# Adjacency unit re-cut from 256 rows × 16 column chunks to 512 rows × 8 column chunks, with the turn, sign, load and diagonal steps rewritten to match

A Trainium2 kernel in raw Bass, reviewed for correctness before it was run.

## The reference

~~~python
import numpy as np
import jax
import jax.numpy as jnp
def _softmax(x, axis=-1):
    return jax.nn.softmax(x, axis=axis)
def _gelu(x):
    return jax.nn.gelu(x, approximate=True)
def _silu(x):
    return jax.nn.silu(x)
def _sigmoid(x):
    return jax.nn.sigmoid(x)
def _layernorm(x, axis=-1, eps=1e-05):
    m = jnp.mean(x, axis=axis, keepdims=True)
    v = jnp.var(x, axis=axis, keepdims=True)
    return (x - m) / jnp.sqrt(v + eps)
def _scatter_add(tgt, idx, src, axis=0):
    return tgt.at[idx].add(src)
def _segment_sum(src, seg, n):
    return jax.ops.segment_sum(src, seg, n)
kernel_name = 'mk_adj_resnorm_d2_adj_r2_09e47f'
def setup_inputs(seed: int=0):
    np.random.seed(seed)
    _w = jnp.asarray
    def _rec_inputs():
        import jax
        import jax.numpy as jnp
        _gk = jax.random.key(seed)
        x = 0.5001 + 0.2887 * jax.random.normal(jax.random.fold_in(_gk, 1), (8192, 64), jnp.float32)
        _a = jax.random.bernoulli(jax.random.fold_in(_gk, 2), 0.000488281, (8192, 8192))
        _a = jnp.logical_or(_a, jnp.swapaxes(_a, -1, -2))
        _a = jnp.logical_or(_a, jnp.eye(8192, dtype=bool))
        _af = _a.astype(jnp.float32)
        _af = _af * jax.random.uniform(jax.random.fold_in(_gk, 3), (8192, 8192), jnp.float32, 0.05, 1)
        adj = _af
        return (x, adj)
    x, adj = _rec_inputs()
    def _L0_gnn_setup():
        import jax, jax.numpy as jnp
        import numpy as np
        N = 5000
        DIM = 64
        F_CONST = 1.0
        B_CONST = 0.1
        R_CONST = 0.01
        key = jax.random.key(seed)
        k1, k2 = jax.random.split(key)
        t = jnp.zeros((1,), dtype=jnp.float32)
        x = jax.random.uniform(k1, (N, DIM), dtype=jnp.float32)
        A = jax.random.uniform(k2, (N, N), dtype=jnp.float32)
        return {'t': t, 'x': x, 'A': A}
    _L0_gnn_all = _L0_gnn_setup()
    _L0_gnn_in = {k: v for k, v in _L0_gnn_all.items() if k in ('t',)}
    del _L0_gnn_all
    def _L1_gnn_setup():
        import jax, jax.numpy as jnp
        import numpy as np
        N = 4096
        H = 64
        ALPHA = 0.2
        NEG_INF = -9000000000000000.0
        def gru_cell(x, h, w_ih, w_hh, b_ih, b_hh):
            gi = x @ w_ih.T + b_ih
            gh = h @ w_hh.T + b_hh
            ir, iz, inn = jnp.split(gi, 3, axis=1)
            hr, hz, hn = jnp.split(gh, 3, axis=1)
            r = jax.nn.sigmoid(ir + hr)
            z = jax.nn.sigmoid(iz + hz)
            n = jnp.tanh(inn + r * hn)
            return (1.0 - z) * n + z * h
        def gat(h, node_adj, edge_adj, W, a):
            hw = h @ W
            h_plus = (node_adj > 0).astype(hw.dtype) @ hw
            h_minus = (node_adj < 0).astype(hw.dtype) @ hw
            e_plus = jax.nn.leaky_relu(jnp.concatenate([h_plus, h_minus], axis=1) @ a, ALPHA)
            e_minus = jax.nn.leaky_relu(jnp.concatenate([h_minus, h_plus], axis=1) @ a, ALPHA)
            att = jnp.where(edge_adj > 0, e_plus, NEG_INF)
            att = jnp.where(edge_adj < 0, e_minus, att)
            att = jax.nn.softmax(att, axis=1)
            return att * edge_adj @ hw
        key = jax.random.key(seed)
        ks = jax.random.split(key, 12)
        f32 = jnp.float32
        inp = {'h': jax.random.normal(ks[0], (N, H), f32), 'node_adj': jax.random.normal(ks[1], (N, N), f32), 'edge_adj': jax.random.normal(ks[2], (N, N), f32), 'W_gat': jax.random.normal(ks[3], (H, H), f32) * (1.414 * np.sqrt(6.0 / (2 * H))), 'a_gat': jax.random.normal(ks[4], (2 * H, 1), f32) * (1.414 * np.sqrt(6.0 / (2 * H + 1))), 'w_ih_e': jax.random.normal(ks[5], (3 * H, 2 * H), f32) * 0.01, 'w_hh_e': jax.random.normal(ks[6], (3 * H, H), f32) * 0.01, 'b_ih_e': jnp.zeros((3 * H,), f32), 'b_hh_e': jnp.zeros((3 * H,), f32), 'w_ih_n': jax.random.normal(ks[7], (3 * H, H), f32) * 0.01, 'w_hh_n': jax.random.normal(ks[8], (3 * H, H), f32) * 0.01, 'b_ih_n': jnp.zeros((3 * H,), f32), 'b_hh_n': jnp.zeros((3 * H,), f32)}
        return inp
    _L1_gnn_all = _L1_gnn_setup()
    _L1_gnn_in = {k: v for k, v in _L1_gnn_all.items() if k in ('W_gat', 'a_gat', 'w_ih_e', 'w_hh_e', 'b_ih_e', 'b_hh_e', 'w_ih_n', 'w_hh_n', 'b_ih_n', 'b_hh_n')}
    del _L1_gnn_all
    return {'x': x, 'adj': adj, 'L0_gnn_t': _L0_gnn_in['t'], 'L1_gnn_W_gat': _L1_gnn_in['W_gat'], 'L1_gnn_a_gat': _L1_gnn_in['a_gat'], 'L1_gnn_w_ih_e': _L1_gnn_in['w_ih_e'], 'L1_gnn_w_hh_e': _L1_gnn_in['w_hh_e'], 'L1_gnn_b_ih_e': _L1_gnn_in['b_ih_e'], 'L1_gnn_b_hh_e': _L1_gnn_in['b_hh_e'], 'L1_gnn_w_ih_n': _L1_gnn_in['w_ih_n'], 'L1_gnn_w_hh_n': _L1_gnn_in['w_hh_n'], 'L1_gnn_b_ih_n': _L1_gnn_in['b_ih_n'], 'L1_gnn_b_hh_n': _L1_gnn_in['b_hh_n']}
def reference(x, adj, L0_gnn_t, L1_gnn_W_gat, L1_gnn_a_gat, L1_gnn_w_ih_e, L1_gnn_w_hh_e, L1_gnn_b_ih_e, L1_gnn_b_hh_e, L1_gnn_w_ih_n, L1_gnn_w_hh_n, L1_gnn_b_ih_n, L1_gnn_b_hh_n):
    import jax
    import jax.numpy as jnp
    def _L0_gnn_ref(t, x, A):
        import jax, jax.numpy as jnp
        import numpy as np
        N = 5000
        DIM = 64
        F_CONST = 1.0
        B_CONST = 0.1
        R_CONST = 0.01
        Ax = A @ x
        outer = R_CONST * jnp.sum(x * Ax, axis=1, keepdims=True)
        return F_CONST - B_CONST * x - outer
    def _L1_gnn_ref(h, node_adj, edge_adj, W_gat, a_gat, w_ih_e, w_hh_e, b_ih_e, b_hh_e, w_ih_n, w_hh_n, b_ih_n, b_hh_n):
        import jax, jax.numpy as jnp
        import numpy as np
        N = 4096
        H = 64
        ALPHA = 0.2
        NEG_INF = -9000000000000000.0
        def gru_cell(x, h, w_ih, w_hh, b_ih, b_hh):
            gi = x @ w_ih.T + b_ih
            gh = h @ w_hh.T + b_hh
            ir, iz, inn = jnp.split(gi, 3, axis=1)
            hr, hz, hn = jnp.split(gh, 3, axis=1)
            r = jax.nn.sigmoid(ir + hr)
            z = jax.nn.sigmoid(iz + hz)
            n = jnp.tanh(inn + r * hn)
            return (1.0 - z) * n + z * h
        def gat(h, node_adj, edge_adj, W, a):
            hw = h @ W
            h_plus = (node_adj > 0).astype(hw.dtype) @ hw
            h_minus = (node_adj < 0).astype(hw.dtype) @ hw
            e_plus = jax.nn.leaky_relu(jnp.concatenate([h_plus, h_minus], axis=1) @ a, ALPHA)
            e_minus = jax.nn.leaky_relu(jnp.concatenate([h_minus, h_plus], axis=1) @ a, ALPHA)
            att = jnp.where(edge_adj > 0, e_plus, NEG_INF)
            att = jnp.where(edge_adj < 0, e_minus, att)
            att = jax.nn.softmax(att, axis=1)
            return att * edge_adj @ hw
        d_node = jnp.diag(node_adj)
        d_edge = jnp.diag(edge_adj)
        A_node = node_adj - jnp.diag(d_node)
        A_edge = edge_adj - jnp.diag(d_edge)
        node_support = jnp.concatenate([(A_node > 0).astype(h.dtype) @ h, (A_node < 0).astype(h.dtype) @ h], axis=1)
        edge_output = gru_cell(node_support, h, w_ih_e, w_hh_e, b_ih_e, b_hh_e)
        edge_support = gat(h, A_node, A_edge, W_gat, a_gat)
        node_output = gru_cell(edge_support, h, w_ih_n, w_hh_n, b_ih_n, b_hh_n)
        return d_edge[:, None] * edge_output + d_node[:, None] * node_output
    x = _layernorm(x + _L0_gnn_ref(L0_gnn_t, x, adj), axis=-1)
    x = _layernorm(x + _L1_gnn_ref(x, adj, adj, L1_gnn_W_gat, L1_gnn_a_gat, L1_gnn_w_ih_e, L1_gnn_w_hh_e, L1_gnn_b_ih_e, L1_gnn_b_hh_e, L1_gnn_w_ih_n, L1_gnn_w_hh_n, L1_gnn_b_ih_n, L1_gnn_b_hh_n), axis=-1)
    return x
_drawn_inputs = setup_inputs
def setup_inputs(seed=0):
    import zlib
    import numpy as np
    out = dict(_drawn_inputs(seed))
    spreads = {'L1_gnn_b_ih_e': (0.0, 0.36),
     'L1_gnn_b_hh_e': (0.0, 0.701),
     'L1_gnn_b_ih_n': (0.0, 0.4),
     'L1_gnn_b_hh_n': (0.0, 0.697)}
    factors = {'L1_gnn_W_gat': 6.741,
     'L1_gnn_w_hh_e': 6.071,
     'L1_gnn_w_ih_n': 6.818,
     'L1_gnn_w_hh_n': 6.075}
    for name, (base, spread) in spreads.items():
        noise = np.random.default_rng([zlib.crc32(name.encode()), seed]).standard_normal(out[name].shape)
        drawn = base * np.exp(spread * noise) if base else spread * noise
        out[name] = jnp.asarray(drawn.astype(out[name].dtype))
    for name, factor in factors.items():
        out[name] = (out[name] * factor).astype(out[name].dtype)
    return out
~~~

## The kernel before

This version passed the check below.

Parts that the change does not touch are left out, as marked.

~~~python
from contextlib import ExitStack
import concourse.bass as bass
from concourse import mybir
P = 128
Q = 32
G = P // Q
BANK = 512
D = 64
EPS = 1e-5
ALPHA = 0.2
NEG_INF = -9000000000000000.0
F_CONST, B_CONST, R_CONST = 1.0, 0.1, 0.01
ALU = mybir.AluOpType
ACT = mybir.ActivationFunctionType
F32 = mybir.dt.float32
BF16 = mybir.dt.bfloat16
F32R = mybir.dt.float32r
U32 = mybir.dt.uint32
I32 = mybir.dt.int32
AX = mybir.AxisListType.X
def carry(eng, s_carry):
    eng.sem_inc(s_carry, 1)
class Chain:
    def __init__(self, eng, sem, base=0):
        self.eng, self.sem, self.base, self.n = eng, sem, base, 0
    def after(self, ins):
        self.n += 1
        ins.then_inc(self.sem, 1)
        self.eng.wait_ge(self.sem, self.base + self.n)
def build_gnn(nc, x, adj, w_gat, a_gat, w_ih_e, w_hh_e, b_ih_e, b_hh_e, w_ih_n, w_hh_n, b_ih_n, b_hh_n, out):
    N = adj.shape[0]
    GQ = N // G
    C = GQ // Q
    NB = N // P
    assert N % 8192 == 0 and x.shape[1] == D
    STRIP = 4 * BANK
    SPT = N // STRIP
    RING = 8
    TPB = RING // SPT
    LNG = 8
    GROUPS = C // LNG
    GC = C // 2
    XG = C // 4
    K = N // BANK
    UC = 16
    SLOTS = 4
    HC = 4
    RH = BANK // Q // 2
    U = 2 * (C // UC)
    MS = 4
    H = 2 * U
    RB = BANK // Q
    scratch = nc.dram_tensor("h_rows", (N, D), F32, kind="Internal").ap()
    stack = ExitStack()
    def sem(name):
        return stack.enter_context(nc.semaphore(name))
    def keep(name, shape, dt):
        return stack.enter_context(nc.sbuf_tensor(name, shape, dt))
    with stack:
        hk = keep("hk", [P, C, D], F32)
        parts = keep("parts", [P, C, 2, D], F32R)
        ring = keep("ring", [P, RING, STRIP], F32)
        at = keep("at", [P, 4, HC, BANK], F32)
        mask = keep("mask", [P, MS, HC, BANK], F32R)
        final = keep("final", [P, 8, BANK], F32)
        ps = stack.enter_context(nc.psum_tensor("ps", [P, 8, BANK], F32))
        ones = keep("ones", [P, P], F32R)
# ... lines 68 to 82 left out
        bhn = keep("bhn", [P, 1], F32)
        not_diag = keep("not_diag", [P, K + U // 2 - 1, Q], F32)
        power = keep("power", [P, LNG], F32)
        keep_x = keep("keep_x", [P, 1], F32)
# ... lines 87 to 134 left out
def one_pass(nc, b):
# ... lines 136 to 139 left out
    with nc.Block() as block:
# ... lines 141 to 149 left out
        def _(act):
            first.scalar(act)
            fast.scalar(act)
        @block.tensor
        def _(pe):
            first.tensor(pe)
            fast.tensor(pe)
            pe.wait_ge(b["s_miss"], 3)
            nc.tensor.matmul(b["ps"][0:1, HN, 0:b["K"]], b["one"][:, :], b["seen_k"][:, :], start=True,
                             stop=True).then_inc(b["s_missed"], 1)
        @block.vector
# ... lines 161 to 164 left out
    with nc.Block() as block:
# ... lines 166 to 173 left out
        @block.scalar
        def _(act):
            with act.If(act.value_load(flag[0:1, 0:1], min_val=0, max_val=1) > 0):
                full.scalar(act)
        @block.tensor
        def _(pe):
            with pe.If(pe.value_load(flag[0:1, 0:1], min_val=0, max_val=1) > 0):
                full.tensor(pe)
        @block.vector
        def _(dve):
            with dve.If(dve.value_load(flag[0:1, 0:1], min_val=0, max_val=1) > 0):
                full.vector(dve)
def load_unit(eng, b, prefix, k, v, groups=(0, 1, 2, 3)):
    RH, UC, GQ, slot = b["RH"], b["UC"], b["GQ"], v % b["SLOTS"]
    wide, rows = v // 2, v % 2
    raw = unit_view(b, slot).rearrange("p (f m) -> p f m", f=RH)
    for g in groups:
        eng.dma_start(
            raw[Q * g:Q * g + Q, :, :],
            b["adj"][bass.ds(k * BANK + rows * (RH * Q), RH * Q),
                     GQ * g + UC * Q * wide:GQ * g + UC * Q * (wide + 1)].rearrange(
                "(f ii) m -> ii f m", ii=Q)).then_inc(b["s_raw"][prefix][slot], 16)
def freed(v):
    return 4 * (v // 2) + v % 2 - 5
def unit_view(b, slot):
    return b["ring"][:, 2 * slot:2 * slot + 2, :].rearrange("p r m -> p (r m)")
def pair_view(t, pair):
    at = 2 * (pair % 2)
    return t[:, at:at + 2, :, :].rearrange("p s c i -> p (s c) i")
def h_rows(b, grp):
    return b["scratch"][P * b["LNG"] * grp:P * b["LNG"] * (grp + 1), :]
def wait_half_back(eng, b, half):
    eng.wait_ge(b["s_hk"][half], 16 * (G - half))
    if half == 1:
        eng.wait_ge(b["s_hk_last"], 16)
def store_rows(eng, b, s_ln, grp, stored):
    LNG = b["LNG"]
    eng.wait_ge(s_ln, grp + 1)
    eng.dma_start(h_rows(b, grp).rearrange("(c p) d -> p c d", p=P),
                  b["xn"][:, LNG * grp:LNG * (grp + 1), :]).then_inc(stored, 16)
def rows_back(eng, b, grp, back):
    g, half, GC = grp // 2, grp % 2, b["GC"]
    eng.dma_start(b["hk"][Q * g:Q * g + Q, GC * half:GC * (half + 1), :],
                  h_rows(b, grp).rearrange("(c q) d -> q c d", q=Q)).then_inc(back, 16)
def compare(nc, dve, b, fast):
    K, s_miss = b["K"], b["s_miss"]
    assert BANK * b["N"] < 1 << 24
    dve.wait_ge(fast.s["mask_ready"], K * b["H"])
    dve.wait_ge(b["s_counts"], 4)
    nc.vector.tensor_reduce(b["seen_k"][:, :], b["seen"][:, :].rearrange("p (k h) -> p k h", k=K), AX,
                            ALU.add).then_inc(s_miss, 1)
    nc.vector.tensor_reduce(b["count_k"][:, :], b["count"][:, :].rearrange("p (k e) -> p k e", k=K), AX,
# ... lines 226 to 236 left out
class First:
    SEMS = (
# ... lines 239 to 242 left out
    def __init__(self, nc, b):
# ... lines 244 to 247 left out
        self.UNITS = b["LNG"] * b["SPT"]
    def load_x(self, eng, part):
        b = self.b
        cs = slice(part * b["C"] // 4, (part + 1) * b["C"] // 4)
        eng.dma_start(b["xn"][:, cs, :], b["x"].rearrange("(c p) d -> p c d", p=P)[:, cs, :]).then_inc(self.s_x[part], 16)
    def sync(self, sp):
        nc, b, s = self.nc, self.b, self.s
        N, STRIP, SPT, RING, TPB, C, adj = (b[n] for n in "N STRIP SPT RING TPB C adj".split())
        for part in range(2):
            self.load_x(sp, part)
        def load(tile, strip, slot):
            sp.dma_start(b["ring"][:, slot, :], adj[bass.ds(P * tile, P), STRIP * strip:STRIP * (strip + 1)]
                         ).then_inc(self.s_strip[slot], 16)
        for part in range(4):
            sp.wait_ge(self.s_x[part], 16)
        for slot in range(RING):
            load(slot // SPT, slot % SPT, slot)
# ... lines 265 to 267 left out
        with sp.Fori(1, C // TPB) as body:
            for slot in range(RING):
                sp.wait_ge(s["gram_free"], 2 + (body - 1) * RING + slot + 1)
                carry(sp, b["s_carry"])
                sp.wait_ge(s["signs_summed"], (body - 1) * RING + slot + 1)
                carry(sp, b["s_carry"])
                load(body * TPB + slot // SPT, slot % SPT, slot)
# ... lines 275 to 295 left out
    def gpsimd(self, pool):
        nc, b, s = self.nc, self.b, self.s
        ident, pick, two, power, keep_x, sq, lsum = (b[n] for n in "ident pick two power keep_x sq lsum".split())
        LNG, XG, GC, GROUPS = b["LNG"], b["XG"], b["GC"], b["GROUPS"]
# ... lines 300 to 366 left out
    def scalar(self, act):
        nc, b, s, ps = self.nc, self.b, self.s, self.b["ps"]
        x2, pair, signs, ring, rowsign = (b[n] for n in "x2 pair signs ring rowsign".split())
        LNG, SPT, RING, GROUPS, XG = (b[n] for n in "LNG SPT RING GROUPS XG".split())
        for part in range(2, 4):
            self.load_x(act, part)
        for q in range(XG):
            act.wait_ge(s["xt_transposed"], q + 1)
            nc.scalar.copy(x2[:, BANK * q:BANK * (q + 1)], ps[:, q % 4, :]).then_inc(s["high_ready"], 1)
        def make_pair(tile):
            if tile >= 2:
# ... lines 378 to 380 left out
            to = pair[:, tile % 2, :, :]
            nc.scalar.copy(to[:, 0, :], x2[:, cols].bitcast(F32)).then_inc(s["pair_ready"], 1)
            nc.scalar.copy(to[lo, 1, :], x2[hi, cols].bitcast(F32)).then_inc(s["pair_ready"], 1)
            nc.scalar.copy(to[hi, 1, :], x2[lo, cols].bitcast(F32)).then_inc(s["pair_ready"], 1)
        act.wait_ge(s["low_ready"], XG)
        make_pair(0)
# ... lines 387 to 406 left out
        for unit in range(GROUPS * self.UNITS):
# ... lines 408 to 411 left out
            nc.scalar.activation(signs[:, unit % 2, :], ring[:, unit % RING, :], ACT.Sign,
                                 accum_out=row_signs[:, unit:unit + 1]).then_inc(s["signs_summed"], 1)
            tile = unit // SPT + 1
            if unit % SPT == 1 and tile < GROUPS * LNG:
# ... lines 416 to 425 left out
        act.wait_ge(s["diagonal_loaded"], 16)
        nc.scalar.activation(b["dsign"][:, :], b["dnat"][:, :], ACT.Sign).then_inc(b["s_dsign"], 1)
    def first_unit(self, act, u):
        strips = self.UNITS * self.b["GROUPS"] - self.b["RING"] + 2 * (u + 1)
# ... lines 430 to 438 left out
    def tensor(self, pe):
        nc, b, s, ps = self.nc, self.b, self.s, self.b["ps"]
        ident, xn, wstage, wT, x2, pair = (b[n] for n in "ident xn wstage wT x2 pair".split())
        XG, SPT, TPB, RING, STRIP, C = (b[n] for n in "XG SPT TPB RING STRIP C".split())
# ... lines 443 to 485 left out
    def vector(self, dve):
        nc, b, s, ps = self.nc, self.b, self.s, self.b["ps"]
        x2, ring, bias, brz, bhn = (b[n] for n in "x2 ring bias brz bhn".split())
        RING, GROUPS, XG, C = b["RING"], b["GROUPS"], b["XG"], b["C"]
# ... lines 490 to 505 left out
        AT = {1: self.shift, 5: self.mean, 9: self.variance}
        def group(grp, first):
            chain = None if first else Chain(dve, s["vector_chain"], (grp - 1) * 3)
            for i in range(self.UNITS):
# ... lines 510 to 515 left out
                nc.vector.scalar_tensor_tensor(
                    out=gram, in0=ring[:, i % RING, :], scalar=1.0, in1=gram, op0=ALU.mult, op1=ALU.mult,
                    accum_out=flat[:, bass.ds(unit, 1)]).then_inc(s["gram_free"], 1)
            assert first or chain.n == 3
        group(0, True)
# ... lines 521 to 529 left out
    def count_signs(self, dve, grp):
        nc, b = self.nc, self.b
        at = bass.ds(grp * b["LNG"], b["LNG"])
        dve.wait_ge(self.s["signs_summed"], (grp + 1) * self.UNITS)
        nc.vector.tensor_reduce(b["count"][:, at], b["rowsign"][:, at, :], AX, ALU.add).then_inc(self.s["signs_counted"], 1)
    def shift(self, dve, grp, chain):
        self.outer_sum(dve, grp, chain).then_inc(self.s["row_shift_ready"], 1)
# ... lines 537 to 552 left out
    def last_mean(self, dve):
        nc, b, chain = self.nc, self.b, self.chain
        hg, wide = self.last_group()
        lsum, sq, grp = b["lsum"], b["sq"], b["GROUPS"] - 1
        chain.after(self.outer_sum(dve, grp, chain))
        chain.after(nc.vector.scalar_tensor_tensor(
            out=sq, in0=hg, scalar=1.0 - B_CONST, in1=lsum[:, 1, :].unsqueeze(2).to_broadcast(wide),
            op0=ALU.mult, op1=ALU.add))
        chain.after(nc.vector.tensor_reduce(lsum[:, 0, :], sq, AX, ALU.add))
        chain.after(nc.vector.tensor_scalar(lsum[:, 1, :], lsum[:, 0, :], 1.0 / D, None, ALU.mult))
    def last_variance(self, dve):
        nc, b, chain = self.nc, self.b, self.chain
        hg, wide = self.last_group()
        lsum, sq, grp = b["lsum"], b["sq"], b["GROUPS"] - 1
        chain.after(nc.vector.tensor_tensor(out=hg, in0=sq, in1=lsum[:, 1, :].unsqueeze(2).to_broadcast(wide),
                                            op=ALU.subtract))
        chain.after(nc.vector.tensor_tensor(out=sq, in0=hg, in1=hg, op=ALU.mult))
# ... lines 570 to 574 left out
    def last_rows(self, dve):
        nc, b = self.nc, self.b
        hg, wide = self.last_group()
        dve.wait_ge(self.s["rstd_ready"], 1)
        dve.wait_ge(self.s["signs_counted"], b["GROUPS"])
        nc.vector.tensor_tensor(out=hg, in0=hg, in1=b["lsum"][:, 3, :].unsqueeze(2).to_broadcast(wide),
                                op=ALU.mult).then_inc(self.s["ln_done"], 1)
    def second_low(self, dve):
        nc, b = self.nc, self.b
        for q in (2, 3):
            cs = slice(q * b["C"] // 4, (q + 1) * b["C"] // 4)
            dve.wait_ge(b["s_hi"][1], q - 1)
            nc.vector.tensor_tensor(out=b["parts"][:, cs, 1, :], in0=b["hk"][:, cs, :],
                                    in1=b["parts"][:, cs, 0, :].bitcast(F32), op=ALU.subtract).then_inc(b["s_lo"][1], 1)
def make_not_diag(nc, pool, b):
    shift = b["U"] // 2
    nc.gpsimd.memset(b["not_diag"][:], 1.0).then_inc(b["s_nd"], 1)
    for g in range(G):
        pool.wait_ge(b["s_nd"], g + 1)
        nd = b["not_diag"][Q * g:Q * g + Q, g * shift + shift - 1, :]
        nc.gpsimd.affine_select(out=nd, in_=nd, compare_op=ALU.not_equal, fill=0.0, base=0,
                                pattern=[[-1, Q]], channel_multiplier=1).then_inc(b["s_nd"], 1)
    pool.wait_ge(b["s_nd"], G + 1)
def no_diagonal(nc, pool, b, prefix, k, u):
    U, UC, RH, SLOTS = b["U"], b["UC"], b["RH"], b["SLOTS"]
    start = (u % 2) * RH * Q
    raw = unit_view(b, u % SLOTS)[:, start:start + Q]
    diag = bass.AP(tensor=raw.tensor, offset=raw.offset, ap=[list(raw.ap[0]), [UC * Q + Q, RH], [1, Q]])
    pool.wait_ge(b["s_raw"][prefix][u % SLOTS], (k * (U // SLOTS) + u // SLOTS + 1) * (16 * G))
    carry(pool, b["s_carry"])
    return nc.gpsimd.tensor_tensor(
        out=diag, in0=diag,
        in1=b["not_diag"][:, bass.ds(k + (U // 2 - 1 - u // 2), 1), :].to_broadcast([P, RH, Q]), op=ALU.mult)
ACC_T, ACC_S, ACC_C = 0, 1, 2
R, Z, IN, HN, MISC = 3, 4, 5, 6, 7
class Fast:
    SEMS = (
        "diagonal_out turned mask_ready weighed_done added_done weighed_copied added_low_copied "
        "weighed_summed summed by_row_ready logits_ready exps_ready probabilities_ready "
        "probabilities_spread scaled ht_turned ht_ready gates tanh_r_ready tanh_z_ready h_part_ready "
        "new_input_ready new_ready state_ready turned_back y_read rows_used variance_ready "
        "rstd_ready result_ready stored staged_loaded chain")
    def __init__(self, nc, b, first):
        self.nc, self.b, self.first = nc, b, first
        self.s = {n: b["sem"]("f_" + n) for n in self.SEMS.split()}
        self.N, self.K, self.U, self.H = b["N"], b["K"], b["U"], b["H"]
    def sync(self, sp):
        b, s, U, K = self.b, self.s, self.U, self.K
        slots = b["SLOTS"]
        def store(k):
            sp.wait_ge(s["result_ready"], k + 1)
            sp.dma_start(b["out"][bass.ds(k * BANK, BANK), :].rearrange("(b p) d -> p b d", p=P),
                         b["yo"]).then_inc(s["stored"], 16)
        def block(k, first, old):
            for u in range(slots if first else 0, U):
                sp.wait_ge(s["turned"], k * (2 * U) + freed(u))
                load_unit(sp, b, "f_", k, u, (0, 1))
                if old is not None and u == slots:
                    store(old)
        block(0, True, None)
        block(1, False, None)
        with sp.Fori(2, K) as k:
            block(k, False, k - 2)
        store(K - 2)
        store(K - 1)
        sp.wait_ge(s["stored"], 16 * (K + 1))
    def gpsimd(self, pool):
        nc, b, s = self.nc, self.b, self.s
        def power(k):
            pool.wait_ge(s["variance_ready"], k + 1)
            nc.gpsimd.tensor_tensor(out=b["ls"][:, 3, :], in0=b["ls"][:, 2, :], in1=b["power"][:, 0:4],
                                    op=ALU.pow).then_inc(s["rstd_ready"], 1)
        def rows(k):
            pool.wait_ge(s["rows_used"], k + 1)
            pool.dma_start(b["stage"][:, :, :], b["scratch"][bass.ds(k * BANK, BANK), :].rearrange(
                "(b p) d -> p b d", p=P)).then_inc(s["staged_loaded"], 16)
        def block(k, prev):
            for u in range(self.U):
                no_diagonal(nc, pool, b, "f_", k, u).then_inc(s["diagonal_out"], 1)
                if prev is None and u == 0:
                    self.first.first_low(pool)
                if prev is None and u == 1:
                    pool.wait_ge(b["s_scr_last"], 16)
                    rows_back(pool, b, last, b["s_hk_last"])
                if prev is not None and u == 0:
                    rows(prev)
        last = b["GROUPS"] - 1
        self.first.last_power(pool)
        store_rows(pool, b, self.first.s["ln_done"], last, b["s_scr_last"])
        block(0, None)
        self.first.count_rows(pool)
        pool.wait_ge(b["s_scr"], 16 * last)
        with pool.Fori(1, self.K) as k:
            block(k, k - 1)
            power(k - 1)
        rows(self.K - 1)
        power(self.K - 1)
    def vector(self, dve):
        nc, b, s, ps = self.nc, self.b, self.s, self.b["ps"]
        H, HC, RH = self.H, b["HC"], b["RH"]
        lo, hi = slice(0, D), slice(D, P)
        sums, wsum, lows, co, ls, y = b["sums"][0], b["wsum"][0], b["lows"], b["co"], b["ls"], b["y"]
        hT, tr, tz, hn, nn = b["hT"], b["tr"], b["tz"], b["hn"], b["nn"]
        wide = [P, 4, D]
        CHAIN = 19
        def of(table, k):
            return b[table][:, bass.ds(k * 4, 4)]
        def turn(k, half, first):
            n = k * H + half
            pair, rows = half // 2, half % 2
            v = 2 * (pair // 2) + rows
            if pair % 2 == 0:
                dve.wait_ge(s["diagonal_out"], k * self.U + v + 1)
            if not (first and half < 4):
                dve.wait_ge(s["weighed_done"], n - rows - 2)
                dve.wait_ge(s["mask_ready"], n - rows - 2)
            raw = unit_view(b, v % b["SLOTS"]).rearrange("p (f c q) -> p f c q", f=RH, q=Q)
            to = pair_view(b["at"], pair)[:, :, RH * Q * rows:RH * Q * (rows + 1)]
            nc.vector.transpose(
                to.rearrange("p c (f q) -> p f c q", q=Q),
                raw[:, :, 2 * HC * (pair % 2):2 * HC * (pair % 2 + 1), :]).then_inc(s["turned"], 1)
        def weighed_sum(k, c):
            dve.wait_ge(s["weighed_copied"], 2 * k + 2)
            nc.vector.tensor_tensor(out=wsum[hi, :], in0=wsum[hi, :], in1=lows[hi, :],
                                    op=ALU.add).then_inc(s["weighed_summed"], 1)
        def added_sum(k, c):
            dve.wait_ge(s["added_low_copied"], k + 1)
            nc.vector.tensor_tensor(out=sums[lo, :], in0=ps[lo, ACC_S, :], in1=lows[lo, :],
                                    op=ALU.add).then_inc(s["summed"], 1)
        def softmax(k, c):
            a, top = co[:, 0, :, 0], co[:, 2, :, 0]
            dve.wait_ge(s["by_row_ready"], k + 1)
            c.after(nc.vector.tensor_copy(a, ps[:, HN, 0:4]))
# ... lines 708 to 713 left out
        def probabilities(k, c):
# ... lines 715 to 721 left out
            nc.vector.tensor_copy(b["prob"][0][:, :, :],
                                  co[:, 7, :, 1:2].to_broadcast(wide)).then_inc(s["probabilities_ready"], 1)
        def scale(k, c):
            dve.wait_ge(s["probabilities_spread"], k + 1)
# ... lines 726 to 742 left out
        def residual(k, c):
            dve.wait_ge(s["turned_back"], k + 1)
            nc.vector.tensor_tensor(
                out=y, in0=ps[:, MISC, 0:4 * D].rearrange("p (b d) -> p b d", d=D),
                in1=of("dnat", k).unsqueeze(2).to_broadcast(wide), op=ALU.mult).then_inc(s["y_read"], 1)
            dve.wait_ge(s["staged_loaded"], (k + 1) * 16)
            dve.wait_ge(s["y_read"], k + 2)
# ... lines 750 to 752 left out
            c.after(nc.vector.tensor_scalar(ls[:, 1, :], ls[:, 0, :], 1.0 / D, None, ALU.mult))
            c.after(nc.vector.tensor_tensor(out=y, in0=y, in1=ls[:, 1, :].unsqueeze(2).to_broadcast(wide),
                                            op=ALU.subtract))
        def variance(k, c):
# ... lines 757 to 759 left out
        def result(k):
            dve.wait_ge(s["rstd_ready"], k + 1)
            dve.wait_ge(s["stored"], k * 16 + 16)
            nc.vector.tensor_tensor(out=b["yo"], in0=y, in1=ls[:, 3, :].unsqueeze(2).to_broadcast(wide),
                                    op=ALU.mult).then_inc(s["result_ready"], 1)
        AT = {4: (added_sum,), 5: (weighed_sum,), 6: (softmax,), 7: (probabilities,), 10: (scale,), 12: (reset,),
              13: (update,), 15: (residual,), 16: (variance,)}
        SEAM = {0: (self.first.last_mean, self.first.last_variance, self.first.last_rows), 8: (self.first.second_low,)}
        def block(k, prev, old):
            c = None if prev is None else Chain(dve, s["chain"], prev * CHAIN)
            for half in range(H + 1):
                for step in SEAM.get(half, ()) if prev is None else ():
                    step(dve)
                if old is not None and half == 1:
                    result(old)
                for step in AT.get(half, ()) if c is not None else ():
                    step(prev, c)
                if k is not None and half < H:
                    turn(k, half, prev is None)
            assert c is None or c.n == CHAIN, c.n
        dve.sem_inc(s["y_read"], 1)
        dve.sem_inc(s["rows_used"], 1)
        dve.sem_inc(s["stored"], 16)
        dve.wait_ge(self.first.s["signs_summed"], self.first.UNITS * b["GROUPS"])
        dve.wait_ge(self.first.s["gram_free"], 2 + self.first.UNITS * b["GROUPS"])
        block(0, None, None)
        block(1, 0, None)
        with dve.Fori(2, self.K) as k:
            block(k, k - 1, k - 2)
        block(None, self.K - 1, self.K - 2)
        result(self.K - 1)
    def scalar(self, act):
        nc, b, s, ps = self.nc, self.b, self.s, self.b["ps"]
        H, U, MS, RH = self.H, self.U, b["MS"], b["RH"]
        lo, hi = slice(0, D), slice(D, P)
        def sign(k, half, first, last):
            n = k * H + half
            act.wait_ge(s["turned"], n + 1)
            if not (first and half < MS):
                act.wait_ge(s["added_done"], n - half % 2 - 2)
            cols = slice(RH * Q * (half % 2), RH * Q * (half % 2 + 1))
            nc.scalar.activation(
                pair_view(b["mask"], half // 2)[:, :, cols], pair_view(b["at"], half // 2)[:, :, cols].bitcast(U32),
                ACT.Sign, accum_out=b["seen"][:, bass.ds(n, 1)]).then_inc(s["mask_ready"], 1)
            u = 2 * (half // 4 + 2) + half % 2
            if half % 4 >= 2 and (u < U or not last):
                load_unit(act, b, "f_", k + u // U, u % U, (2, 3))
        def weighed_copies(k):
            act.wait_ge(s["weighed_done"], (k + 1) * H)
            nc.scalar.copy(b["lows"][hi, :], ps[lo, ACC_T, :]).then_inc(s["weighed_copied"], 1)
            nc.scalar.copy(b["wsum"][0][hi, :], ps[hi, ACC_T, :]).then_inc(s["weighed_copied"], 1)
        def added_low(k):
            act.wait_ge(s["added_done"], (k + 1) * H)
            nc.scalar.copy(b["lows"][lo, :], ps[hi, ACC_S, :]).then_inc(s["added_low_copied"], 1)
        def exps(k):
            act.wait_ge(s["logits_ready"], k + 1)
            nc.scalar.activation(b["co"][:, 4, :, 0:2], b["co"][:, 3, :, 0:2], ACT.Exp).then_inc(s["exps_ready"], 1)
        def state_in(k):
# ... lines 818 to 834 left out
        AT = {1: (weighed_copies,), 2: (added_low,), 6: (exps,), 7: (state_in,), 11: (gates,), 12: (new,)}
        def block(k, first, prev, last):
            for half in range(H + 1):
                if prev is not None:
                    for step in AT.get(half, ()):
                        step(prev)
                if first and half in (0, 7):
                    self.first.high(act, 1 if half else 0)
                if k is not None and half < H:
                    sign(k, half, first, last)
        block(0, True, None, False)
# ... lines 846 to 849 left out
    def tensor(self, pe):
        nc, b, s, ps = self.nc, self.b, self.s, self.b["ps"]
        H, HC, MS = self.H, b["HC"], b["MS"]
        lo, hi = slice(0, D), slice(D, P)
        h, parts = b["hk"], b["parts"][:, :, :, :].rearrange("p c e d -> p c (e d)")
        sums, wsum = b["sums"][0], b["wsum"][0]
        mm = nc.tensor.matmul
        def weigh(k, half, first):
            if half == 0 and not first:
                pe.wait_ge(s["weighed_copied"], 2 * k)
            if first and half in (0, H // 2):
                wait_half_back(pe, b, half // (H // 2))
            pe.wait_ge(s["turned"], k * H + half - half % 2 + 2)
            for cl in range(HC):
                c = half * HC + cl
                o = ps[D * (cl % 2):D * (cl % 2) + D, ACC_T, :]
                last = mm(o, h[:, c, :], b["at"][:, half % 4, cl, :], start=c < 2, stop=c >= H * HC - 2)
            last.then_inc(s["weighed_done"], 1)
        def add(k, half, first):
            if half == 0 and not first:
                pe.wait_ge(s["added_low_copied"], k)
                pe.wait_ge(s["summed"], k)
            if first and half in (0, H // 2):
                pe.wait_ge(b["s_lo"][half // (H // 2)], 1 + half // (H // 2))
            pe.wait_ge(s["mask_ready"], k * H + half - half % 2 + 2)
            for cl in range(HC):
                c = half * HC + cl
                last = mm(ps[:, ACC_S, :], parts[:, c, :], b["mask"][:, half % MS, cl, :], start=c == 0,
                          stop=c == H * HC - 1)
            last.then_inc(s["added_done"], 1)
        def turn_h(k):
            pe.wait_ge(s["staged_loaded"], (k + 1) * 16)
            pe.wait_ge(s["y_read"], k + 1)
            for i in range(4):
                for half in range(2):
                    last = mm(ps[D * half:D * half + D, MISC, P * i:P * i + P], b["stage"][:, i, :], b["ident"][:],
                              start=True, stop=True)
# ... lines 887 to 916 left out
        AT = {1: (small,), 2: (turn_h,), 3: (spread,), 4: (gates,), 6: (back,)}
        def block(k, first, prev):
            for pair in range(H // 2):
                for step in AT.get(pair, ()) if prev is not None else ():
                    step(prev)
                if k is not None:
                    for half in (2 * pair, 2 * pair + 1):
                        weigh(k, half, first)
                    for half in (2 * pair, 2 * pair + 1):
                        add(k, half, first)
        block(0, True, None)
# ... lines 928 to 930 left out
class Full:
    SEMS = (
        "diagonal_out turned split_ready mask_ready weighed_done added_done weighed_low_copied "
        "added_low_copied count_copied added_copied weighed_copied summed by_row_ready "
        "probabilities_ready exps_ready logits_ready probabilities_spread scaled ht_turned ht_ready "
# ... lines 936 to 941 left out
        self.N, self.K, self.U, self.H = b["N"], b["K"], b["U"], b["H"]
    def products_done(self, k):
        return (k + 1) * (self.H * 2) + 1
    def each_block(self, eng, body):
        body(0, True)
        with eng.Fori(1, self.K) as k:
            body(k, False)
    def sync(self, sp):
        b, s, U = self.b, self.s, self.U
        slots = b["SLOTS"]
        for u in range(U):
            if u >= slots:
                sp.wait_ge(s["turned"], 4 * (u // 2 - 1))
            load_unit(sp, b, "g_", 0, u)
        with sp.Fori(1, self.K) as k:
            for u in range(U):
                sp.wait_ge(s["turned"], k * (2 * U) + 4 * (u // 2 - 1))
                load_unit(sp, b, "g_", k, u)
    def gpsimd(self, pool):
        nc, b, s = self.nc, self.b, self.s
        with pool.Fori(0, self.K) as k:
            for u in range(self.U):
                no_diagonal(nc, pool, b, "g_", k, u).then_inc(s["diagonal_out"], 1)
            pool.wait_ge(s["variance_ready"], k + 1)
            nc.gpsimd.tensor_tensor(out=b["ls"][:, 3, :], in0=b["ls"][:, 2, :], in1=b["power"][:, 0:4],
                                    op=ALU.pow).then_inc(s["rstd_ready"], 1)
    def vector(self, dve):
        nc, b, s, ps = self.nc, self.b, self.s, self.b["ps"]
        H, HC, RB, N = self.H, b["HC"], b["RB"], self.N
        hi = slice(D, P)
        CHAIN = 32
        def turn(k, half):
            n = k * H + half
            wide, part = half // 4, half % 4
            if part == 0:
                dve.wait_ge(s["diagonal_out"], k * self.U + 2 * wide + 2)
            raw = b["ring"][:, 4 * (wide % 2):4 * (wide % 2) + 4, :].rearrange("p r m -> p (r m)").rearrange(
                "p (f c q) -> p f c q", f=RB, q=Q)
            nc.vector.transpose(
                b["at"][:, 0, :, :].rearrange("p c (f q) -> p f c q", q=Q),
                raw[:, :, HC * part:HC * part + HC, :]).then_inc(s["turned"], 1)
            dve.wait_ge(s["turned"], n + 1)
            for i, sign in enumerate((1.0, -1.0)):
                m = n * 2 + i
                dve.wait_ge(s["added_done"], m + 1)
                dve.wait_ge(s["weighed_done"], m + 1)
                nc.vector.tensor_scalar(b["at"][:, 1, :, :], b["at"][:, 0, :, :], sign, 0.0,
                                        ALU.mult, ALU.max).then_inc(s["split_ready"], 1)
                nc.vector.tensor_scalar(b["mask"][:, 0, :, :], b["at"][:, 0, :, :], sign, 0.0,
                                        ALU.mult, ALU.is_gt).then_inc(s["mask_ready"], 1)
                dve.wait_ge(s["split_ready"], m + 1)
                dve.wait_ge(s["mask_ready"], m + 1)
        def evac(k, c):
            dve.wait_ge(s["added_done"], self.products_done(k))
            for i in range(2):
                wsum, sums = b["wsum"][i][hi, :], b["sums"][i][0:D, :]
# ... lines 998 to 1005 left out
        def softmax(k, c):
# ... lines 1007 to 1009 left out
            dve.wait_ge(s["by_row_ready"], k + 1)
            for part in (0, 2):
                c.after(nc.vector.tensor_copy(
                    en[:, :, part:part + 2],
                    ps[:, HN, 0:16].rearrange("p (b e) -> p b e", b=4)[:, :, part:part + 2]))
            c.after(nc.vector.scalar_tensor_tensor(out=col(0), in0=logit, scalar=ALPHA, in1=logit,
                                                   op0=ALU.mult, op1=ALU.max))
# ... lines 1017 to 1030 left out
        def probabilities(k, c):
# ... lines 1032 to 1040 left out
            for i in range(2):
                c.after(nc.vector.tensor_tensor(out=co[:, 7, :, 1 + i], in0=co[:, 4, :, i], in1=co[:, 7, :, 0],
                                                op=ALU.mult))
                nc.vector.tensor_copy(b["prob"][i][:, :, :],
                                      co[:, 7, :, 1 + i:2 + i].to_broadcast([P, 4, D])).then_inc(s["probabilities_ready"], 1)
        def scale(k, c):
            dve.wait_ge(s["probabilities_spread"], k + 1)
# ... lines 1048 to 1069 left out
        def norm(k, c):
# ... lines 1071 to 1073 left out
            nc.vector.tensor_tensor(
                out=y, in0=ps[:, MISC, 0:4 * D].rearrange("p (b d) -> p b d", d=D),
                in1=b["dnat"][:, bass.ds(k * 4, 4)].unsqueeze(2).to_broadcast(wide), op=ALU.mult).then_inc(s["y_read"], 1)
            dve.wait_ge(s["y_read"], k + 2)
            nc.vector.tensor_tensor(out=y, in0=y, in1=b["nat"][:, :, :],
# ... lines 1079 to 1104 left out
    def scalar(self, act):
# ... lines 1106 to 1109 left out
        def body(k, first):
# ... lines 1111 to 1116 left out
            act.dma_start(b["nat"][:, :, :], chunk_rows(k)).then_inc(s["rows_loaded"], 16)
            act.wait_ge(s["added_done"], self.products_done(k))
            for i in range(2):
                if i == 1:
# ... lines 1121 to 1146 left out
    def tensor(self, pe):
        nc, b, s, ps = self.nc, self.b, self.s, self.b["ps"]
        H, HC = self.H, b["HC"]
# ... lines 1150 to 1152 left out
        def products(k, half, first):
            for i in range(2):
# ... lines 1155 to 1159 left out
                for cl in range(HC):
                    c = half * HC + cl
                    o = ps[D * (cl % 2):D * (cl % 2) + D, 3 * i + ACC_T, :]
                    last = mm(o, h[:, c, :], b["at"][:, 1, cl, :], start=c < 2, stop=c >= H * HC - 2)
                last.then_inc(s["weighed_done"], 1)
                if half == 0 and i == 0 and not first:
                    pe.wait_ge(s["added_low_copied"], k * 2)
                    pe.wait_ge(s["added_copied"], k * 2)
                    pe.wait_ge(s["count_copied"], k * 2)
                pe.wait_ge(s["mask_ready"], n + 1)
                for cl in range(HC):
                    c = half * HC + cl
                    ends = dict(start=c == 0, stop=c == H * HC - 1)
                    mm(ps[:, 3 * i + ACC_S, :], parts[:, c, :], b["mask"][:, 0, cl, :], **ends)
                    last = mm(ps[:, 3 * i + ACC_C, :], b["ones"][:, :], b["mask"][:, 0, cl, :], **ends)
                last.then_inc(s["added_done"], 1)
        def body(k, first):
            for half in range(H):
# ... lines 1178 to 1224 left out
_INS = ["x", "adj", "L1_gnn_W_gat", "L1_gnn_a_gat", "L1_gnn_w_ih_e", "L1_gnn_w_hh_e", "L1_gnn_b_ih_e",
        "L1_gnn_b_hh_e", "L1_gnn_w_ih_n", "L1_gnn_w_hh_n", "L1_gnn_b_ih_n", "L1_gnn_b_hh_n"]
def kernel(**inputs):
# ... lines 1228 to 1233 left out
    for name in _INS:
        a = _np.ascontiguousarray(inputs[name])
        arrays[f"in_{name}"] = a
        args.append(nc.dram_tensor(f"in_{name}", a.shape, _mybir.dt.from_np(a.dtype), kind="ExternalInput").ap())
    shape = inputs["x"].shape
    out = nc.dram_tensor("out_0", shape, _mybir.dt.float32, kind="ExternalOutput").ap()
# ... lines 1240 to 1242 left out
~~~

## The change

Each ring slot now holds all 512 rows of a block for eight column chunks per quadrant, instead of half the rows for sixteen. One half-step then turns and signs exactly one slot of `at` and `mask`, so the pair views and the `freed` arithmetic go away. The waits on `turned`, `mask_ready`, `weighed_done` and `added_done` become one count per half. Slots should be freed and consumers started earlier, with the same products in the same order.

~~~diff
--- before.py
+++ after.py
@@ -41,13 +41,12 @@
     GROUPS = C // LNG
     GC = C // 2
     XG = C // 4
     K = N // BANK
-    UC = 16
+    UC = 8
+    U = C // UC
     SLOTS = 4
-    HC = 4
-    RH = BANK // Q // 2
-    U = 2 * (C // UC)
+    HC = UC // 2
     MS = 4
     H = 2 * U
     RB = BANK // Q
     scratch = nc.dram_tensor("h_rows", (N, D), F32, kind="Internal").ap()
@@ -182,25 +181,18 @@
         @block.vector
         def _(dve):
             with dve.If(dve.value_load(flag[0:1, 0:1], min_val=0, max_val=1) > 0):
                 full.vector(dve)
-def load_unit(eng, b, prefix, k, v, groups=(0, 1, 2, 3)):
-    RH, UC, GQ, slot = b["RH"], b["UC"], b["GQ"], v % b["SLOTS"]
-    wide, rows = v // 2, v % 2
-    raw = unit_view(b, slot).rearrange("p (f m) -> p f m", f=RH)
+def load_unit(eng, b, prefix, k, u, groups=(0, 1, 2, 3)):
+    RB, UC, GQ, slot = b["RB"], b["UC"], b["GQ"], u % b["SLOTS"]
+    raw = unit_view(b, slot).rearrange("p (f m) -> p f m", f=RB)
     for g in groups:
         eng.dma_start(
             raw[Q * g:Q * g + Q, :, :],
-            b["adj"][bass.ds(k * BANK + rows * (RH * Q), RH * Q),
-                     GQ * g + UC * Q * wide:GQ * g + UC * Q * (wide + 1)].rearrange(
+            b["adj"][bass.ds(k * BANK, BANK), GQ * g + UC * Q * u:GQ * g + UC * Q * (u + 1)].rearrange(
                 "(f ii) m -> ii f m", ii=Q)).then_inc(b["s_raw"][prefix][slot], 16)
-def freed(v):
-    return 4 * (v // 2) + v % 2 - 5
 def unit_view(b, slot):
     return b["ring"][:, 2 * slot:2 * slot + 2, :].rearrange("p r m -> p (r m)")
-def pair_view(t, pair):
-    at = 2 * (pair % 2)
-    return t[:, at:at + 2, :, :].rearrange("p s c i -> p (s c) i")
 def h_rows(b, grp):
     return b["scratch"][P * b["LNG"] * grp:P * b["LNG"] * (grp + 1), :]
 def wait_half_back(eng, b, half):
     eng.wait_ge(b["s_hk"][half], 16 * (G - half))
@@ -595,17 +587,16 @@
         nc.gpsimd.affine_select(out=nd, in_=nd, compare_op=ALU.not_equal, fill=0.0, base=0,
                                 pattern=[[-1, Q]], channel_multiplier=1).then_inc(b["s_nd"], 1)
     pool.wait_ge(b["s_nd"], G + 1)
 def no_diagonal(nc, pool, b, prefix, k, u):
-    U, UC, RH, SLOTS = b["U"], b["UC"], b["RH"], b["SLOTS"]
-    start = (u % 2) * RH * Q
-    raw = unit_view(b, u % SLOTS)[:, start:start + Q]
-    diag = bass.AP(tensor=raw.tensor, offset=raw.offset, ap=[list(raw.ap[0]), [UC * Q + Q, RH], [1, Q]])
+    U, UC, SLOTS = b["U"], b["UC"], b["SLOTS"]
+    raw = unit_view(b, u % SLOTS)[:, (u % 2) * UC * (UC * Q):(u % 2 + 1) * UC * (UC * Q)]
+    diag = bass.AP(tensor=raw.tensor, offset=raw.offset, ap=[list(raw.ap[0]), [UC * Q + Q, UC], [1, Q]])
     pool.wait_ge(b["s_raw"][prefix][u % SLOTS], (k * (U // SLOTS) + u // SLOTS + 1) * (16 * G))
     carry(pool, b["s_carry"])
     return nc.gpsimd.tensor_tensor(
         out=diag, in0=diag,
-        in1=b["not_diag"][:, bass.ds(k + (U // 2 - 1 - u // 2), 1), :].to_broadcast([P, RH, Q]), op=ALU.mult)
+        in1=b["not_diag"][:, bass.ds(k + (U // 2 - 1 - u // 2), 1), :].to_broadcast([P, UC, Q]), op=ALU.mult)
 ACC_T, ACC_S, ACC_C = 0, 1, 2
 R, Z, IN, HN, MISC = 3, 4, 5, 6, 7
 class Fast:
     SEMS = (
@@ -626,9 +617,9 @@
             sp.dma_start(b["out"][bass.ds(k * BANK, BANK), :].rearrange("(b p) d -> p b d", p=P),
                          b["yo"]).then_inc(s["stored"], 16)
         def block(k, first, old):
             for u in range(slots if first else 0, U):
-                sp.wait_ge(s["turned"], k * (2 * U) + freed(u))
+                sp.wait_ge(s["turned"], k * (2 * U) + 2 * (u + 1 - slots))
                 load_unit(sp, b, "f_", k, u, (0, 1))
                 if old is not None and u == slots:
                     store(old)
         block(0, True, None)
@@ -670,9 +661,9 @@
         rows(self.K - 1)
         power(self.K - 1)
     def vector(self, dve):
         nc, b, s, ps = self.nc, self.b, self.s, self.b["ps"]
-        H, HC, RH = self.H, b["HC"], b["RH"]
+        H, HC, RB = self.H, b["HC"], b["RB"]
         lo, hi = slice(0, D), slice(D, P)
         sums, wsum, lows, co, ls, y = b["sums"][0], b["wsum"][0], b["lows"], b["co"], b["ls"], b["y"]
         hT, tr, tz, hn, nn = b["hT"], b["tr"], b["tz"], b["hn"], b["nn"]
         wide = [P, 4, D]
@@ -680,20 +671,18 @@
         def of(table, k):
             return b[table][:, bass.ds(k * 4, 4)]
         def turn(k, half, first):
             n = k * H + half
-            pair, rows = half // 2, half % 2
-            v = 2 * (pair // 2) + rows
-            if pair % 2 == 0:
-                dve.wait_ge(s["diagonal_out"], k * self.U + v + 1)
+            u, part = half // 2, half % 2
+            if part == 0:
+                dve.wait_ge(s["diagonal_out"], k * self.U + u + 1)
             if not (first and half < 4):
-                dve.wait_ge(s["weighed_done"], n - rows - 2)
-                dve.wait_ge(s["mask_ready"], n - rows - 2)
-            raw = unit_view(b, v % b["SLOTS"]).rearrange("p (f c q) -> p f c q", f=RH, q=Q)
-            to = pair_view(b["at"], pair)[:, :, RH * Q * rows:RH * Q * (rows + 1)]
+                dve.wait_ge(s["weighed_done"], n - 3)
+                dve.wait_ge(s["mask_ready"], n - 3)
+            raw = unit_view(b, u % b["SLOTS"]).rearrange("p (f c q) -> p f c q", f=RB, q=Q)
             nc.vector.transpose(
-                to.rearrange("p c (f q) -> p f c q", q=Q),
-                raw[:, :, 2 * HC * (pair % 2):2 * HC * (pair % 2 + 1), :]).then_inc(s["turned"], 1)
+                b["at"][:, half % 4, :, :].rearrange("p c (f q) -> p f c q", q=Q),
+                raw[:, :, HC * part:HC * part + HC, :]).then_inc(s["turned"], 1)
         def weighed_sum(k, c):
             dve.wait_ge(s["weighed_copied"], 2 * k + 2)
             nc.vector.tensor_tensor(out=wsum[hi, :], in0=wsum[hi, :], in1=lows[hi, :],
                                     op=ALU.add).then_inc(s["weighed_summed"], 1)
@@ -789,21 +778,21 @@
         block(None, self.K - 1, self.K - 2)
         result(self.K - 1)
     def scalar(self, act):
         nc, b, s, ps = self.nc, self.b, self.s, self.b["ps"]
-        H, U, MS, RH = self.H, self.U, b["MS"], b["RH"]
+        H, U, MS, SLOTS = self.H, self.U, b["MS"], b["SLOTS"]
         lo, hi = slice(0, D), slice(D, P)
         def sign(k, half, first, last):
             n = k * H + half
             act.wait_ge(s["turned"], n + 1)
             if not (first and half < MS):
-                act.wait_ge(s["added_done"], n - half % 2 - 2)
-            cols = slice(RH * Q * (half % 2), RH * Q * (half % 2 + 1))
+                act.wait_ge(s["added_done"], n - MS + 1)
             nc.scalar.activation(
-                pair_view(b["mask"], half // 2)[:, :, cols], pair_view(b["at"], half // 2)[:, :, cols].bitcast(U32),
-                ACT.Sign, accum_out=b["seen"][:, bass.ds(n, 1)]).then_inc(s["mask_ready"], 1)
-            u = 2 * (half // 4 + 2) + half % 2
-            if half % 4 >= 2 and (u < U or not last):
+                b["mask"][:, half % MS, :, :].rearrange("p c i -> p (c i)"),
+                b["at"][:, half % 4, :, :].rearrange("p c i -> p (c i)").bitcast(U32), ACT.Sign,
+                accum_out=b["seen"][:, bass.ds(n, 1)]).then_inc(s["mask_ready"], 1)
+            u = half // 2 + SLOTS
+            if half % 2 == 1 and (u < U or not last):
                 load_unit(act, b, "f_", k + u // U, u % U, (2, 3))
         def weighed_copies(k):
             act.wait_ge(s["weighed_done"], (k + 1) * H)
             nc.scalar.copy(b["lows"][hi, :], ps[lo, ACC_T, :]).then_inc(s["weighed_copied"], 1)
@@ -858,9 +847,9 @@
             if half == 0 and not first:
                 pe.wait_ge(s["weighed_copied"], 2 * k)
             if first and half in (0, H // 2):
                 wait_half_back(pe, b, half // (H // 2))
-            pe.wait_ge(s["turned"], k * H + half - half % 2 + 2)
+            pe.wait_ge(s["turned"], k * H + half + 1)
             for cl in range(HC):
                 c = half * HC + cl
                 o = ps[D * (cl % 2):D * (cl % 2) + D, ACC_T, :]
                 last = mm(o, h[:, c, :], b["at"][:, half % 4, cl, :], start=c < 2, stop=c >= H * HC - 2)
@@ -870,9 +859,9 @@
                 pe.wait_ge(s["added_low_copied"], k)
                 pe.wait_ge(s["summed"], k)
             if first and half in (0, H // 2):
                 pe.wait_ge(b["s_lo"][half // (H // 2)], 1 + half // (H // 2))
-            pe.wait_ge(s["mask_ready"], k * H + half - half % 2 + 2)
+            pe.wait_ge(s["mask_ready"], k * H + half + 1)
             for cl in range(HC):
                 c = half * HC + cl
                 last = mm(ps[:, ACC_S, :], parts[:, c, :], b["mask"][:, half % MS, cl, :], start=c == 0,
                           stop=c == H * HC - 1)
@@ -950,13 +939,13 @@
         b, s, U = self.b, self.s, self.U
         slots = b["SLOTS"]
         for u in range(U):
             if u >= slots:
-                sp.wait_ge(s["turned"], 4 * (u // 2 - 1))
+                sp.wait_ge(s["turned"], 2 * (u + 1 - slots))
             load_unit(sp, b, "g_", 0, u)
         with sp.Fori(1, self.K) as k:
             for u in range(U):
-                sp.wait_ge(s["turned"], k * (2 * U) + 4 * (u // 2 - 1))
+                sp.wait_ge(s["turned"], k * (2 * U) + 2 * (u + 1 - slots))
                 load_unit(sp, b, "g_", k, u)
     def gpsimd(self, pool):
         nc, b, s = self.nc, self.b, self.s
         with pool.Fori(0, self.K) as k:
@@ -971,13 +960,12 @@
         hi = slice(D, P)
         CHAIN = 32
         def turn(k, half):
             n = k * H + half
-            wide, part = half // 4, half % 4
+            u, part = half // 2, half % 2
             if part == 0:
-                dve.wait_ge(s["diagonal_out"], k * self.U + 2 * wide + 2)
-            raw = b["ring"][:, 4 * (wide % 2):4 * (wide % 2) + 4, :].rearrange("p r m -> p (r m)").rearrange(
-                "p (f c q) -> p f c q", f=RB, q=Q)
+                dve.wait_ge(s["diagonal_out"], k * self.U + u + 1)
+            raw = unit_view(b, u % b["SLOTS"]).rearrange("p (f c q) -> p f c q", f=RB, q=Q)
             nc.vector.transpose(
                 b["at"][:, 0, :, :].rearrange("p c (f q) -> p f c q", q=Q),
                 raw[:, :, HC * part:HC * part + HC, :]).then_inc(s["turned"], 1)
             dve.wait_ge(s["turned"], n + 1)
~~~

## The check

The check is the build for the chip, then a run in the instruction-level simulator with its race detector on. The run must end, and the outputs must be finite and agree with the reference within bounds. The ways it can end:

A. it passes
B. a data race: two accesses to the same memory (SBUF, PSUM or DRAM) that nothing orders, a PSUM bank conflict among them
C. a semaphore race: a wait that different increments can meet, or an increment or clear that is not ordered with a wait and can change what the wait sees
D. deadlock or hang: instructions wait on each other for ever, whether the build finds the cycle, the simulator stops, or the run times out
E. NaN or inf turns up in an output or on the way
F. wrong values: finite, but they differ from the reference by more than the check allows
G. a read of memory that was never written or still holds another tile's data, or an access out of bounds
H. the build refuses the kernel: no space, an operand or instruction that the hardware rules do not allow, or a check of the builder such as low-precision accumulation
I. the chip stops the program with an error

## The review, before the run

Constants with N = 8192: C = 64, K = 16, RB = 16, UC = 8, U = 8, HC = 4, H = 16, SLOTS = 4. U, HC and H keep their old values, so the shapes of `at`, `mask`, `seen` and `not_diag` do not change.

**Slot layout.** A slot is 2 × 2048 = 4096 floats, and 16 × 256 = 4096 fills it. `load_unit` writes `[32, 16, 256]` from 512 rows and 256 columns at `GQ * g + 256 * u`. Eight units cover the 2048 columns of a quadrant.

**Diagonal.** This place deserves the least trust, because it is a hand-built access pattern. The diagonal needs 16k + f = 64g + 8u + c, so f − c is 0 for even u and 8 for odd u, both with u//2 = k − 4g.
- The start is `(u % 2) * UC * (UC * Q)`, which is 0 or 2048. Row 8 at pitch 256 is 2048.
- Steps `[288, 8], [1, 32]` reach 7·288 + 31 = 2047, inside the slot.
- The table index `k + 3 - u // 2` hits the zeroed entry 4g + 3 exactly when u//2 = k − 4g. Its maximum is 18, and the table has 19 entries.

**Turn and column order.** `raw[:, :, HC * part:HC * part + HC, :]` gives chunk 8u + 4·part + cl = 4·half + cl. That is the `c` that `weigh` and `add` use for `h` and `parts`. The output view `p c (f q) -> p f c q` puts row 32f + ii at its place in 512. Full already built this transpose shape.

**`at` reuse.** Turn n overwrites slot n % 4, last used by half n − 4. Waiting for `weighed_done` and `mask_ready` at n − 3 covers the PE and ACT readers. Each half writes its whole slot, so `turned >= k*H + half + 1` is enough for `weigh`.

**`mask` reuse.** `added_done >= n - MS + 1` = n − 3 covers add n − 4. `add` waits for `mask_ready` at n + 1.

**Ring reuse.** Unit u replaces unit u − 4, whose two halves bring `turned` to 2(u − 3), as SP waits. For block k, u = 0 this is 16k − 6, which is turn 9 of block k − 1, the second half of unit 4.
ACT loads quadrants 2 and 3 after an odd half 2j + 1, having waited for `turned` ≥ 16k + 2j + 2. It loads unit j + 4, and `last` suppresses u ≥ 8.

**Counts.** Every unit still gets four DMAs, so 64 per slot use. Pool waits for `(2k + u//4 + 1) * 64`. A slot's next loads follow its turn, which follows pool's wait, so early increments cannot meet it. Pool's `diagonal_out` carries the DMA ordering to DVE; the odd half reads the same unit.

**Deadlock.** The Fast waits on `turned`, `weighed_done`, `mask_ready`, `added_done` and `diagonal_out` are equal to or weaker than before at each half. SP thresholds for units 4..7 go from 3, 4, 7, 8 to 2, 4, 6, 8. ACT loads move from after halves 2, 3, 6, 7 to after 1, 3, 5, 7. The side steps stay at their halves. Two tight points close:
- `added_sum` at DVE half 4 needs ACT's copy at half 2, before any sign that needs add(k, 0).
- `small` at PE pair 1 comes after weigh(k, 0) and weigh(k, 1), which turns 4 and 5 need.

SP's `store(old)` after u = 4 waits for a result DVE produced before turn(k, 1).

**First seam.** All of `at` and `mask` is first written after DVE's waits for the last `signs_summed` and `gram_free`. Halves 1 to 3 cover the same pairs of slots as before, so buffers sharing this memory gain no new exposure.

**Sign and count.** Each activation covers 4 × 512 = 2048 elements, as before. `seen` has one column per half and its sum per block is unchanged, so the flag stays 0 for these non-negative inputs and Full does not run. Its new waits are also right: `2 * (u + 1 - slots)` and `k*U + u + 1`.

**Build.** `RB`, `UC`, `SLOTS` and `HC` are already read from `b`. `RH`, `freed` and `pair_view` have no visible user left. A left-out line using one of them is the remaining risk.

**Numerics.** Accumulation order over c is the same.

Chances: A 93, B 2, C 1, D 1, E 0, F 1, G 1, H 1, I 0.

Forecast: A.

## The result

The version passed the check. It also gave the right result on a Trainium2 chip.

## Which parts matter

Each of these was run through the same check:

- the change without its part at lines 862 to 874 (from `pe.wait_ge(s["turned"], k * H + half - half % 2 + 2)`) of the kernel before: passed the check
- the change without its part at lines 954 to 979 (from `sp.wait_ge(s["turned"], 4 * (u // 2 - 1))`) of the kernel before: passed the check

## Why

The change moves one axis of the ring layout, and every reader on the path that runs moved with it. With N = 8192: UC = 8, U = 8, HC = 4, H = 16, and a slot holds 16 × 256 = 4096 floats.

**Diagonal.** A diagonal block needs 16k + f = 64g + 8u + c. So f − c is 0 for even u and 8 for odd u.
- The new start `(u % 2) * UC * (UC * Q)` is 0 or 2048, which is row 8 at pitch 256.
- The steps `[UC * Q + Q, UC], [1, Q]` reach 7·288 + 31 = 2047 past the start, which for odd units is the slot's last element.
- Keeping the old start, 256, would begin odd units at row 1. Diagonal entries would then stay in, and the values that Fast computes would be wrong.
- Sixteen steps instead of eight would reach 4351, past the slot. That matters because the Trainium skill (SBUF — State Buffer) says an engine runs on along the same partition past a row's end. Neither slip was run.

**Ring reuse.** SP's `k * (2 * U) + 2 * (u + 1 - slots)` asks for both turns of unit u − 4. For k = 0, u = 4 that is 2. ACT loads unit `half // 2 + SLOTS` after an odd half, when `turned` is at least n + 1, so the same two turns are done. A threshold one lower would let a DMA write a slot while its second half is still being turned. Not run.

**Loads against the diagonal.** Four DMAs add 64 to a slot's semaphore, and pool waits for the full multiple of 64. The Trainium skill (DMA: Bandwidth & Descriptors) says only the full count shows that the data landed. The slot's next four loads follow its turns, which follow `diagonal_out`, so early increments of a later trip cannot meet the wait.

**`at` and `mask`.** Turn n rewrites `at` slot n % 4, last used by half n − 4. Counts of n − 3 on `weighed_done` and `mask_ready` prove that half's `weigh` matmuls and sign are done. `added_done >= n - MS + 1` does the same for `mask`. One half now fills exactly one slot, so PE may wait for `half + 1`. A count of n − 4 would leave half n − 4 unproven. Not run.

**Progress.** At each half, Fast's changed waits are equal to or weaker than before. SP's thresholds for units 4 to 7 go from 3, 4, 7, 8 to 2, 4, 6, 8. ACT's loads come at the same half or one earlier. Nothing that finished before can block on these counts.

**Products.** On PE, half h of a block still multiplies chunks 4h to 4h + 3, so `h`, `parts` and the accumulation order are unchanged. HC stays even, so `start=c < 2` still opens both partition halves of ACC_T.

**Runs with a part left out.**
- With the old PE waits, `half - half % 2 + 2`, the version passed. Those waits are stronger on even halves and equal on odd ones. The looser waits are therefore not needed for the right result; that they are safe rests on the counts above and on the pass of the full change.
- With the old Full load waits and turn, the version also passed. That turn reads four 2048-float strips of the ring as `[16, 16, 32]`, while the new `load_unit` puts `[16, 8, 32]` in each pair of strips. It would misread the data if it ran. The pass is explained if the flag stays 0 for these inputs and Full is skipped.

**Not settled.** Full's new waits and view look right on paper (`k * self.U + u + 1`, `unit_view(b, u % b["SLOTS"])`), but the passes give no evidence on them beyond that they build. The handover from First rests partly on lines not printed; there the clean check is the evidence.

## On a chip

This version also gave the right result on a Trainium2 chip, so for these inputs the path that runs has a chip result behind it, though one result cannot cover every timing. A simulator pass alone would not show that the looser waits hold under the chip's own DMA and engine timing; from the code, that rests on the semaphore counts worked out above. Full stays open on the chip too, since by the code and the run with its old part it appears to be skipped there.

## The review in hindsight

The forecast was right. Two steps decided it.

The first was working the hand-built diagonal pattern to its extremes: start 0 or 2048, reach 2047, zeroed table entry at u//2 = k − 4g. The second was comparing Fast's changed waits with their predecessors ("equal to or weaker than before at each half"), which closed the deadlock question without simulating schedules.

The review also said that Full does not run on these inputs. The run with Full's old part, which would misread the new layout, bears this out. It follows that "Its new waits are also right" is a reading of code that no run tested, and the review did not draw that line.

One sentence is looser than it should be: "Halves 1 to 3 cover the same pairs of slots as before, so buffers sharing this memory gain no new exposure." After half 1 the covered set is indeed the same. Half 0, however, now fills all of `at` slot 0, where the old version wrote the first 256 rows of slots 0 and 1. Part of slot 0, and at half 2 part of slot 2, is thus written one half earlier. The DVE waits on `signs_summed` and `gram_free` named just before come ahead of both writes, and the check found nothing.

## What to carry to other kernels

When a buffer's layout changes, list every reader of it, including those behind a runtime flag. Here a version with the old reader in the fallback still passed, so a pass said nothing about that path's results. For a hand-built access pattern, compute the first and last offset for both parities against the slot's size, because an engine runs on along the partition. When waits are loosened, show for each buffer that the new counts still cover the last use by every engine that touches it, and check that no wait became stronger.
